# Hand-scheduled single-core kernel in five engine programs: layernorm, decayed linear attention in 128-token chunks, top-8 expert-bias FFN, gated residual

A Trainium2 kernel in raw Bass, reviewed for correctness before it was run.

## The reference

~~~python
import numpy as np
import jax
import jax.numpy as jnp
def _softmax(x, axis=-1):
    return jax.nn.softmax(x, axis=axis)
def _gelu(x):
    return jax.nn.gelu(x, approximate=True)
def _silu(x):
    return jax.nn.silu(x)
def _sigmoid(x):
    return jax.nn.sigmoid(x)
def _layernorm(x, axis=-1, eps=1e-05):
    m = jnp.mean(x, axis=axis, keepdims=True)
    v = jnp.var(x, axis=axis, keepdims=True)
    return (x - m) / jnp.sqrt(v + eps)
def _scatter_add(tgt, idx, src, axis=0):
    return tgt.at[idx].add(src)
def _segment_sum(src, seg, n):
    return jax.ops.segment_sum(src, seg, n)
kernel_name = 'mk_recurrent_d1_jaxref_r4_9e49bf'
def setup_inputs(seed: int=0):
    np.random.seed(seed)
    _w = jnp.asarray
    def _L0_attn_setup():
        import jax, jax.numpy as jnp
        import numpy as np
        B, N, H = (2, 1024, 512)
        NH, HD = (16, 128)
        BLK = 64
        EPS = 1e-06
        def _lightning_attn(x, slope_rate, w_qkv, w_gate, w_out, norm_w):
            b, n, _ = x.shape
            h, d = (NH, HD)
            nb = n // BLK
            qkv = jax.nn.silu(jnp.einsum('bnf,of->bno', x, w_qkv))
            qkv = qkv.reshape(b, n, h, 3 * d)
            q, k, v = jnp.split(qkv, 3, axis=-1)
            q = q.transpose(0, 2, 1, 3)
            k = k.transpose(0, 2, 1, 3)
            v = v.transpose(0, 2, 1, 3)
            s = slope_rate.astype(jnp.float32)
            arr = jnp.arange(1, BLK + 1, dtype=jnp.float32)
            q_decay = jnp.exp(-s * arr[:, None])
            k_decay = jnp.exp(-s * (BLK - arr)[:, None])
            idx = arr[:, None] - arr[None, :]
            diag_decay = jnp.where(idx >= 0, jnp.exp(-s * idx), 0.0)
            block_decay = jnp.exp(-s * BLK)
            qb = q.reshape(b, h, nb, BLK, d).transpose(2, 0, 1, 3, 4)
            kb = k.reshape(b, h, nb, BLK, d).transpose(2, 0, 1, 3, 4)
            vb = v.reshape(b, h, nb, BLK, d).transpose(2, 0, 1, 3, 4)
            def step(kv, blk):
                qi, ki, vi = blk
                o_inter = jnp.einsum('bhmd,bhde->bhme', qi * q_decay, kv)
                qk = jnp.einsum('bhmd,bhnd->bhmn', qi, ki) * diag_decay
                o_intra = jnp.einsum('bhmn,bhne->bhme', qk, vi)
                kv_new = block_decay * kv + jnp.einsum('bhmd,bhme->bhde', ki * k_decay, vi)
                return (kv_new, o_inter + o_intra)
            kv0 = jnp.zeros((b, h, d, d), dtype=jnp.float32)
            _, out = jax.lax.scan(step, kv0, (qb, kb, vb))
            out = out.transpose(1, 2, 0, 3, 4).reshape(b, h, n, d)
            out = out.transpose(0, 2, 1, 3).reshape(b, n, h * d)
            var = jnp.mean(out * out, axis=-1, keepdims=True)
            out = norm_w * (out * jax.lax.rsqrt(var + EPS))
            gate = jax.nn.sigmoid(jnp.einsum('bnf,of->bno', x, w_gate))
            return jnp.einsum('bno,fo->bnf', gate * out, w_out)
        key = jax.random.key(seed)
        ks = jax.random.split(key, 5)
        scale = 0.02
        x = jax.random.normal(ks[0], (B, N, H), dtype=jnp.float32)
        slopes = (1.0 / 2.0 ** (8.0 * np.arange(1, NH + 1) / NH)).astype(np.float32)
        slope_rate = jnp.asarray(slopes).reshape(NH, 1, 1)
        w_qkv = jax.random.normal(ks[1], (3 * NH * HD, H), dtype=jnp.float32) * scale
        w_gate = jax.random.normal(ks[2], (NH * HD, H), dtype=jnp.float32) * scale
        w_out = jax.random.normal(ks[3], (H, NH * HD), dtype=jnp.float32) * scale
        norm_w = jnp.ones((NH * HD,), dtype=jnp.float32)
        return {'hidden_states': x, 'slope_rate': slope_rate, 'w_qkv': w_qkv, 'w_gate': w_gate, 'w_out': w_out, 'norm_w': norm_w}
    _L0_attn_in = _L0_attn_setup()
    def _L0_ffn_setup():
        import jax, jax.numpy as jnp
        import numpy as np
        TOP_K = 8
        key = jax.random.key(seed)
        k1, k2, k3 = jax.random.split(key, 3)
        B, S, H, E = (4, 1024, 512, 64)
        hidden_states = jax.random.normal(k1, (B, S, H), dtype=jnp.float32)
        router_weight = jax.random.normal(k2, (E, H), dtype=jnp.float32)
        router_bias = jnp.zeros((E,), dtype=jnp.float32)
        expert_bias = jax.random.normal(k3, (E, H), dtype=jnp.float32) * 0.1
        return {'hidden_states': hidden_states, 'router_weight': router_weight, 'router_bias': router_bias, 'expert_bias': expert_bias}
    _L0_ffn_in = _L0_ffn_setup()
    _d = {'L0_attn_hidden_states': _L0_attn_in['hidden_states'], 'L0_attn_slope_rate': _L0_attn_in['slope_rate'], 'L0_attn_w_qkv': _L0_attn_in['w_qkv'], 'L0_attn_w_gate': _L0_attn_in['w_gate'], 'L0_attn_w_out': _L0_attn_in['w_out'], 'L0_attn_norm_w': _L0_attn_in['norm_w'], 'L0_ffn_router_weight': _L0_ffn_in['router_weight'], 'L0_ffn_router_bias': _L0_ffn_in['router_bias'], 'L0_ffn_expert_bias': _L0_ffn_in['expert_bias']}
    _x0 = _d['L0_attn_hidden_states']
    _d['L0_attn_hidden_states'] = jax.random.normal(jax.random.fold_in(jax.random.key(seed), 1), (4, 512, 512), dtype=_x0.dtype)
    del _x0
    return _d
def reference(L0_attn_hidden_states, L0_attn_slope_rate, L0_attn_w_qkv, L0_attn_w_gate, L0_attn_w_out, L0_attn_norm_w, L0_ffn_router_weight, L0_ffn_router_bias, L0_ffn_expert_bias):
    def _L0_attn_ref(hidden_states, slope_rate, w_qkv, w_gate, w_out, norm_w):
        import jax, jax.numpy as jnp
        import numpy as np
        B, N, H = (2, 1024, 512)
        NH, HD = (16, 128)
        BLK = 64
        EPS = 1e-06
        def _lightning_attn(x, slope_rate, w_qkv, w_gate, w_out, norm_w):
            b, n, _ = x.shape
            h, d = (NH, HD)
            nb = n // BLK
            qkv = jax.nn.silu(jnp.einsum('bnf,of->bno', x, w_qkv))
            qkv = qkv.reshape(b, n, h, 3 * d)
            q, k, v = jnp.split(qkv, 3, axis=-1)
            q = q.transpose(0, 2, 1, 3)
            k = k.transpose(0, 2, 1, 3)
            v = v.transpose(0, 2, 1, 3)
            s = slope_rate.astype(jnp.float32)
            arr = jnp.arange(1, BLK + 1, dtype=jnp.float32)
            q_decay = jnp.exp(-s * arr[:, None])
            k_decay = jnp.exp(-s * (BLK - arr)[:, None])
            idx = arr[:, None] - arr[None, :]
            diag_decay = jnp.where(idx >= 0, jnp.exp(-s * idx), 0.0)
            block_decay = jnp.exp(-s * BLK)
            qb = q.reshape(b, h, nb, BLK, d).transpose(2, 0, 1, 3, 4)
            kb = k.reshape(b, h, nb, BLK, d).transpose(2, 0, 1, 3, 4)
            vb = v.reshape(b, h, nb, BLK, d).transpose(2, 0, 1, 3, 4)
            def step(kv, blk):
                qi, ki, vi = blk
                o_inter = jnp.einsum('bhmd,bhde->bhme', qi * q_decay, kv)
                qk = jnp.einsum('bhmd,bhnd->bhmn', qi, ki) * diag_decay
                o_intra = jnp.einsum('bhmn,bhne->bhme', qk, vi)
                kv_new = block_decay * kv + jnp.einsum('bhmd,bhme->bhde', ki * k_decay, vi)
                return (kv_new, o_inter + o_intra)
            kv0 = jnp.zeros((b, h, d, d), dtype=jnp.float32)
            _, out = jax.lax.scan(step, kv0, (qb, kb, vb))
            out = out.transpose(1, 2, 0, 3, 4).reshape(b, h, n, d)
            out = out.transpose(0, 2, 1, 3).reshape(b, n, h * d)
            var = jnp.mean(out * out, axis=-1, keepdims=True)
            out = norm_w * (out * jax.lax.rsqrt(var + EPS))
            gate = jax.nn.sigmoid(jnp.einsum('bnf,of->bno', x, w_gate))
            return jnp.einsum('bno,fo->bnf', gate * out, w_out)
        return _lightning_attn(hidden_states, slope_rate, w_qkv, w_gate, w_out, norm_w)
    def _L0_ffn_ref(hidden_states, router_weight, router_bias, expert_bias):
        import jax, jax.numpy as jnp
        import numpy as np
        TOP_K = 8
        B, S, H = hidden_states.shape
        flat = hidden_states.reshape(B * S, H)
        logits = jnp.einsum('th,eh->te', flat, router_weight) + router_bias
        scores = jax.nn.softmax(logits, axis=-1)
        topk_w, topk_idx = jax.lax.top_k(scores, TOP_K)
        gathered_bias = expert_bias[topk_idx]
        out = flat * jnp.sum(topk_w, axis=-1, keepdims=True) + jnp.einsum('tk,tkh->th', topk_w, gathered_bias)
        return out.reshape(B, S, H)
    x = L0_attn_hidden_states
    xn = _layernorm(x, axis=-1)
    s = _L0_attn_ref(xn, L0_attn_slope_rate, L0_attn_w_qkv, L0_attn_w_gate, L0_attn_w_out, L0_attn_norm_w)
    g = _silu(_L0_ffn_ref(xn, L0_ffn_router_weight, L0_ffn_router_bias, L0_ffn_expert_bias))
    x = x + s * g
    return x
_drawn_inputs = setup_inputs
def setup_inputs(seed=0):
    import zlib
    import numpy as np
    out = dict(_drawn_inputs(seed))
    spreads = {'L0_attn_norm_w': (1.0, 0.2), 'L0_ffn_router_bias': (0.0, 0.1)}
    factors = {}
    for name, (base, spread) in spreads.items():
        noise = np.random.default_rng([zlib.crc32(name.encode()), seed]).standard_normal(out[name].shape)
        drawn = base * np.exp(spread * noise) if base else spread * noise
        out[name] = jnp.asarray(drawn.astype(out[name].dtype))
    for name, factor in factors.items():
        out[name] = (out[name] * factor).astype(out[name].dtype)
    return out
~~~

## The kernel

A first version; none has passed the check yet.

The kernel computes the whole layer in raw Bass. It records one instruction list per engine and orders the lists with counting semaphores. Projections and the router run as three-term split float32r matmuls, and attention keeps a decayed state over four chunks of 128 tokens. Each head pair's weights stream through a three-slot staging ring and serve two batches before the next pair arrives. Layernorm, FFN and RMS work is slotted into named points of the attention steps.

~~~python
from contextlib import ExitStack
import concourse.bass as bass
from concourse import mybir
F32 = mybir.dt.float32
F32R = mybir.dt.float32r
ALU = mybir.AluOpType
ACT = mybir.ActivationFunctionType
AX = mybir.AxisListType
NB = 4
T = 512
H = 512
NH = 16
HD = 128
NE = 64
C = 128
NPAIR = NH // 2
STEPS = 2 * NPAIR * 2
LN_EPS = 1e-5
RMS_EPS = 1e-6
def build(nc, x, wp, nw, slope, rw, rb, eb, out):
    def half(j):
        return j // 16
    def pair(j):
        return (j % 16) // 2
    def bl(j):
        return j % 2
    def batch(j):
        return 2 * half(j) + bl(j)
    def load(j):
        return j // 2
    with ExitStack() as ctx:
        def sb(name, shape, dt=F32):
            return ctx.enter_context(nc.sbuf_tensor(name, shape, dt))
        def pb(name):
            return ctx.enter_context(nc.psum_tensor(name, [128, 512], F32))
        def sem(name):
            return ctx.enter_context(nc.semaphore(name))
        XH = sb("XH", [128, 2, 4, T], F32R)
        XL = sb("XL", [128, 2, 4, T], F32R)
        WH = sb("WH", [128, 4, 1024], F32R)
        WL = sb("WL", [128, 4, 1024], F32R)
        OH = sb("OH", [128, 1024], F32R)
        OL = sb("OL", [128, 1024], F32R)
        STG = sb("STG", [128, 3, 1024])
        Y = sb("Y", [128, 2, 4, H])
        Q = sb("Q", [128, 2, T])
        K = sb("K", [128, 2, T])
        G = sb("G", [128, 2, T])
        V = sb("V", [128, 2, 4, 2 * HD])
        P = sb("P", [128, T])
        QD = sb("QD", [128, 3 * C])
        KD = sb("KD", [128, 3 * C])
        KV = sb("KV", [128, 3 * C])
        GF = sb("GF", [128, T])
        GH = sb("GH", [128, 2, T], F32R)
        GL = sb("GL", [128, 2, T], F32R)
        O2 = sb("O2", [128, T])
        SS = sb("SS", [128, 2, T])
        D = sb("D", [128, NH, C])
        QE = sb("QE", [128, NH, C])
        XG = sb("XG", [128, 3, 4, H])
        XF = sb("XF", [128, 2, H])
        RW = sb("RW", [128, 4, NE])
        RH = sb("RH", [128, 4, 128], F32R)
        RL = sb("RL", [128, 4, 128], F32R)
        RB = sb("RB", [NE, 1])
        EB = sb("EB", [NE, H])
        LG = sb("LG", [NE, T])
        WT = sb("WT", [NE, T])
        L = sb("L", [128, 4, NE])
        SC = sb("SC", [128, 4, NE])
        RP = sb("RP", [128, 4, NE])
        M8 = sb("M8", [128, 4, 8])
        mx = sb("mx", [128, 4])
        zs = sb("zs", [128, 4])
        rz = sb("rz", [128, 4])
        sw = sb("sw", [128, 4])
        ident = sb("ident", [128, 128])
        ones = sb("ones", [128, 1])
        half_ = sb("half_", [128, 4])
        ix = sb("ix", [128, C])
        iq = sb("iq", [128, C])
        ik = sb("ik", [128, 1])
        NW = sb("NW", [128, NH])
        SL = sb("SL", [128, NH])
        NS = sb("NS", [128, NH])
        KE = sb("KE", [128, NH])
        BE = sb("BE", [128, NH])
        st6 = sb("st6", [128, 4, 6])
        mv = sb("mv", [128, 4, 2])
        ve = sb("ve", [128, 4])
        rs = sb("rs", [128, 4])
        sv = sb("sv", [128, 4])
        rr = sb("rr", [128, 4])
        PB = [pb("PB0"), pb("PB1")]
        PS = pb("PS")
        PT = pb("PT")
        PO = pb("PO")
        PY = [pb("PY0"), pb("PY1")]
        PM = pb("PM")
        s_x = [sem(f"s_x{i}") for i in range(4)]
        s_xf = [sem(f"s_xf{i}") for i in range(2)]
        s_stg = [sem(f"s_stg{i}") for i in range(3)]
        s_sl = sem("s_sl")
        s_nw = sem("s_nw")
        s_rw = sem("s_rw")
        s_rb = sem("s_rb")
        s_eb = sem("s_eb")
        s_out = [sem(f"s_out{i}") for i in range(2)]
        s_dc = sem("s_dc")
        s_pc = sem("s_pc")
        s_ac = sem("s_ac")
        s_id = sem("s_id")
        s_ix = sem("s_ix")
        s_da = sem("s_da")
        s_de = sem("s_de")
        s_D = sem("s_D")
        s_qa = sem("s_qa")
        s_qe = sem("s_qe")
        s_ke = sem("s_ke")
        s_ve = sem("s_ve")
        s_rs = sem("s_rs")
        s_xn = sem("s_xn")
        s_xt = sem("s_xt")
        s_xh = sem("s_xh")
        s_xl = sem("s_xl")
        s_r = sem("s_r")
        s_lg = sem("s_lg")
        s_lb = sem("s_lb")
        s_lt = sem("s_lt")
        s_lm = sem("s_lm")
        s_le = sem("s_le")
        s_w = sem("s_w")
        s_wt = sem("s_wt")
        s_wc = sem("s_wc")
        s_f = sem("s_f")
        s_fa = sem("s_fa")
        s_fg = sem("s_fg")
        s_p = sem("s_p")
        s_e = sem("s_e")
        s_s = sem("s_s")
        s_t = sem("s_t")
        s_kd = sem("s_kd")
        s_u = sem("s_u")
        s_kv = sem("s_kv")
        s_pm = sem("s_pm")
        s_qd = sem("s_qd")
        s_o = sem("s_o")
        s_g = sem("s_g")
        s_gh = sem("s_gh")
        s_gl = sem("s_gl")
        s_sq = sem("s_sq")
        s_ss = sem("s_ss")
        s_wh = sem("s_wh")
        s_wl = sem("s_wl")
        s_w0 = sem("s_w0")
        s_y = sem("s_y")
        s_ya = sem("s_ya")
        s_sm = sem("s_sm")
        s_sv = sem("s_sv")
        s_rr = sem("s_rr")
        s_fo = sem("s_fo")
        s_z = sem("s_z")
        prog = {e: [] for e in ("pe", "act", "dve", "pool", "sp")}
        waited = {e: {} for e in prog}
        def do(e, f):
            prog[e].append(f)
        def wait(e, s, v):
            if v > waited[e].get(s.name, 0):
                waited[e][s.name] = v
                prog[e].append(lambda eng: eng.wait_ge(s, v))
        own = {"dve": [s_dc, 0], "pool": [s_pc, 0], "act": [s_ac, 0]}
        def chain(e, f):
            o = own[e]
            o[1] += 1
            do(e, lambda eng: f(eng).then_inc(o[0], 1))
            wait(e, o[0], o[1])
        def mm3(eng, o, ah, al, bh, bl_, first, last):
            eng.matmul(o, ah, bh, start=first, stop=False)
            eng.matmul(o, ah, bl_, start=False, stop=False)
            return eng.matmul(o, al, bh, start=False, stop=last)
        def f32(ap):
            return ap.bitcast(F32)
        def constants():
            do("act", lambda e: e.dma_start(SL[:, :], slope.partition_broadcast(128)).then_inc(s_sl, 16))
            do("act", lambda e: e.dma_start(NW[:, :], nw).then_inc(s_nw, 16))
            do("act", lambda e: e.dma_start(RW[:, :, :], rw).then_inc(s_rw, 16))
            do("act", lambda e: e.dma_start(RB[:, :], rb).then_inc(s_rb, 16))
            do("act", lambda e: e.dma_start(EB[:, :], eb).then_inc(s_eb, 16))
            do("pool", lambda e: e.iota(ix[:, :], [[1, C]], base=0, channel_multiplier=-1,
                                        allow_small_or_imprecise_dtypes=True).then_inc(s_pc, 1))
            do("pool", lambda e: e.memset(ident[:, :], 0.0).then_inc(s_pc, 1))
            own["pool"][1] += 2
            wait("pool", s_pc, 2)
            do("pool", lambda e: e.tensor_scalar(ix[:, :], ix[:, :], 0.0, None, ALU.max).then_inc(s_ix, 1))
            do("pool", lambda e: e.affine_select(out=ident[:, :], in_=ident[:, :], compare_op=ALU.not_equal,
                                                 fill=1.0, base=0, pattern=[[-1, 128]],
                                                 channel_multiplier=1).then_inc(s_id, 1))
            do("pool", lambda e: e.memset(half_[:, :], -0.5).then_inc(s_pc, 1))
            do("pool", lambda e: e.memset(ones[:, :], 1.0).then_inc(s_id, 1))
            do("pool", lambda e: e.memset(SS[:, 0, :], 0.0).then_inc(s_z, 1))
            do("pool", lambda e: e.memset(SS[:, 1, :], 0.0).then_inc(s_z, 1))
            do("pool", lambda e: e.iota(ik[:, :], [[0, 1]], base=C - 1, channel_multiplier=-1,
                                        allow_small_or_imprecise_dtypes=True).then_inc(s_ix, 1))
            do("pool", lambda e: e.iota(iq[:, :], [[1, C]], base=1, channel_multiplier=0,
                                        allow_small_or_imprecise_dtypes=True).then_inc(s_pc, 1))
            do("pool", lambda e: e.memset(f32(RH[:, :, :]), 0.0).then_inc(s_id, 1))
            do("pool", lambda e: e.memset(f32(RL[:, :, :]), 0.0).then_inc(s_id, 1))
            own["pool"][1] += 2
            wait("dve", s_sl, 16)
            chain("dve", lambda e: e.tensor_scalar(NS[:, :], SL[:, :], -1.0, None, ALU.mult))
            wait("dve", s_ix, 1)
            do("dve", lambda e: e.tensor_tensor(
                D[:, :, :], ix[:, :].unsqueeze(1).to_broadcast([128, NH, C]),
                NS[:, :].unsqueeze(2).to_broadcast([128, NH, C]), ALU.mult).then_inc(s_da, 1))
            wait("act", s_da, 1)
            do("act", lambda e: e.activation(D[:, :, :], D[:, :, :], ACT.Exp).then_inc(s_de, 1))
            wait("act", s_ix, 2)
            do("act", lambda e: e.activation(KE[:, :], NS[:, :], ACT.Exp, scale=ik[:, 0:1]).then_inc(s_ke, 1))
            do("act", lambda e: e.activation(BE[:, :], NS[:, :], ACT.Exp, scale=float(C)).then_inc(s_ke, 1))
        def constants2():
            wait("pool", s_pc, own["pool"][1])
            wait("pool", s_da, 1)
            do("pool", lambda e: e.tensor_tensor(
                QE[:, :, :], iq[:, :].unsqueeze(1).to_broadcast([128, NH, C]),
                NS[:, :].unsqueeze(2).to_broadcast([128, NH, C]), ALU.mult).then_inc(s_qa, 1))
            wait("pool", s_de, 1)
            do("pool", lambda e: e.affine_select(out=D[:, :, :], in_=D[:, :, :], compare_op=ALU.is_ge,
                                                 fill=0.0, base=0, pattern=[[0, NH], [1, C]],
                                                 channel_multiplier=-1).then_inc(s_D, 1))
            wait("act", s_qa, 1)
            do("act", lambda e: e.activation(QE[:, :, :], QE[:, :, :], ACT.Exp).then_inc(s_qe, 1))
        def router_parts():
            wait("dve", s_rw, 16)
            wait("dve", s_id, 4)
            chain("dve", lambda e: e.tensor_copy(RH[:, :, 0:NE], RW[:, :, :]))
            do("dve", lambda e: e.tensor_tensor(RL[:, :, 0:NE], RW[:, :, :], f32(RH[:, :, 0:NE]),
                                                ALU.subtract).then_inc(s_r, 1))
        def w_load(n):
            g, c = divmod(n, 5)
            if n >= 3:
                wait("sp", s_wl, n - 3)
            do("sp", lambda e: e.dma_start(STG[:, n % 3, :], wp[g % NPAIR, c]).then_inc(s_stg[n % 3], 16))
        def w_ready(e, n):
            wait(e, s_wh, n + 1)
            if n == 0:
                wait(e, s_w0, 1)
            else:
                wait(e, s_wl, n)
        def w_split(n):
            g, c = divmod(n, 5)
            src = STG[:, n % 3, :]
            wait("dve", s_stg[n % 3], 16 * (n // 3 + 1))
            hi, lo = (WH[:, c, :], WL[:, c, :]) if c < 4 else (OH[:, :], OL[:, :])
            if g:
                j = 2 * g - 1
                if c < 4:
                    wait("dve", s_p, 8 * j + 2 * c + 2)
                else:
                    wait("dve", s_y, 4 * (j + 1))
            if c == 4:
                wait("dve", s_nw, 16)
                p = g % NPAIR
                for r in range(2):
                    part = STG[:, n % 3, r * 512:(r + 1) * 512]
                    chain("dve", lambda e, part=part, r=r: e.tensor_scalar(
                        part, part, NW[:, 2 * p + r:2 * p + r + 1], None, ALU.mult))
            do("dve", lambda e: e.tensor_copy(hi, src).then_inc(s_wh, 1))
            if n == 0:
                wait("dve", s_wh, 1)
                do("dve", lambda e: e.tensor_tensor(lo, src, f32(hi), ALU.subtract).then_inc(s_w0, 1))
            else:
                wait("pool", s_wh, n + 1)
                do("pool", lambda e: e.tensor_tensor(lo, src, f32(hi), ALU.subtract).then_inc(s_wl, 1))
            if n + 3 < 5 * 16:
                w_load(n + 3)
        def x_load(b):
            if b == 3:
                wait("sp", s_fo, 4)
            for t in range(4):
                do("sp", lambda e, t=t: e.dma_start(XG[:, b % 3, t, :], x[b, t * 128:(t + 1) * 128, :])
                   .then_inc(s_x[t], 16))
        def norm(b):
            for t in range(4):
                wait("dve", s_x[t], 16 * (b + 1))
                do("dve", lambda e, t=t: e.bn_stats(st6[:, t, :], XG[:, b % 3, t, :]).then_inc(s_dc, 1))
                own["dve"][1] += 1
            wait("dve", s_dc, own["dve"][1])
            for t in range(4):
                do("dve", lambda e, t=t: e.bn_aggr(mv[:, t, :], st6[:, t, :]).then_inc(s_dc, 1))
                own["dve"][1] += 1
            wait("dve", s_dc, own["dve"][1])
            do("dve", lambda e: e.tensor_scalar(ve[:, :], mv[:, :, 1], LN_EPS, None, ALU.add).then_inc(s_ve, 1))
            wait("pool", s_ve, b + 1)
            do("pool", lambda e: e.tensor_tensor(rs[:, :], ve[:, :], half_[:, :], ALU.pow).then_inc(s_rs, 1))
            wait("dve", s_rs, b + 1)
            for t in range(4):
                xt = XG[:, b % 3, t, :]
                do("dve", lambda e, t=t, xt=xt: e.tensor_scalar(
                    xt, xt, mv[:, t, 0:1], rs[:, t:t + 1], ALU.subtract, ALU.mult).then_inc(s_xn, 1))
        pm_read = [None]
        def pm_free():
            if pm_read[0] is not None:
                wait("pe", *pm_read[0])
        def turn(b, t, bank):
            n = 4 * b + t + 1
            wait("pe", s_id, 1)
            wait("pe", s_xn, n)
            if bank is PM:
                pm_free()
                pm_read[0] = (s_xl, n)
            def pe(e):
                for a in range(4):
                    i = e.transpose(bank[:, a * 128:(a + 1) * 128],
                                    XG[:, b % 3, t, a * 128:(a + 1) * 128], ident[:, :])
                i.then_inc(s_xt, 1)
            do("pe", pe)
            src = bank[:, :].rearrange("p (a n) -> p a n", a=4)
            dh = XH[:, b % 2, :, t * 128:(t + 1) * 128]
            dl = XL[:, b % 2, :, t * 128:(t + 1) * 128]
            wait("act", s_xt, n)
            do("act", lambda e: e.activation(dh, src, ACT.Copy).then_inc(s_xh, 1))
            wait("dve", s_xh, n)
            do("dve", lambda e: e.tensor_tensor(dl, src, f32(dh), ALU.subtract).then_inc(s_xl, 1))
        def ffn_logits(b):
            wait("pe", s_r, 1)
            wait("pe", s_xl, 4 * b + 4)
            pm_free()
            pm_read[0] = (s_lb, b + 1)
            def pe(e):
                for a in range(4):
                    i = mm3(e, PM[:, :], RH[:, a, :], RL[:, a, :], XH[:, b % 2, a, :], XL[:, b % 2, a, :],
                            a == 0, a == 3)
                i.then_inc(s_lg, 1)
            do("pe", pe)
            wait("act", s_lg, b + 1)
            wait("act", s_rb, 16)
            do("act", lambda e: e.activation(LG[:, :], PM[0:NE, :], ACT.Identity, bias=RB[:, 0:1])
               .then_inc(s_lb, 1))
        def ffn_top(b):
            wait("pe", s_lb, b + 1)
            pm_free()
            pm_read[0] = (s_lm, b + 1)
            def pe(e):
                for t in range(4):
                    i = e.transpose(PM[:, t * NE:(t + 1) * NE], LG[:, t * 128:(t + 1) * 128],
                                    ident[0:NE, 0:NE])
                i.then_inc(s_lt, 1)
            do("pe", pe)
            src = PM[:, 0:4 * NE].rearrange("p (t e) -> p t e", t=4)
            wait("dve", s_lt, b + 1)
            chain("dve", lambda e: e.tensor_reduce(mx[:, :], src, AX.X, ALU.max))
            do("dve", lambda e: e.tensor_tensor(L[:, :, :], src, mx[:, :].unsqueeze(2).to_broadcast([128, 4, NE]),
                                                ALU.subtract).then_inc(s_lm, 1))
            wait("act", s_lm, b + 1)
            do("act", lambda e: e.activation(L[:, :, :], L[:, :, :], ACT.Exp).then_inc(s_le, 1))
            wait("dve", s_le, b + 1)
            chain("dve", lambda e: e.tensor_reduce(zs[:, :], L[:, :, :], AX.X, ALU.add))
            chain("dve", lambda e: e.reciprocal(rz[:, :], zs[:, :]))
            chain("dve", lambda e: e.tensor_tensor(SC[:, :, :], L[:, :, :],
                                                   rz[:, :].unsqueeze(2).to_broadcast([128, 4, NE]), ALU.mult))
            for t in range(4):
                do("dve", lambda e, t=t: e.max(M8[:, t, :], SC[:, t, :]).then_inc(s_dc, 1))
                own["dve"][1] += 1
            wait("dve", s_dc, own["dve"][1])
            for t in range(4):
                do("dve", lambda e, t=t: e.match_replace(RP[:, t, :], M8[:, t, :], SC[:, t, :], 0.0)
                   .then_inc(s_dc, 1))
                own["dve"][1] += 1
            chain("dve", lambda e: e.tensor_reduce(sw[:, :], M8[:, :, :], AX.X, ALU.add))
            do("dve", lambda e: e.tensor_tensor(SC[:, :, :], SC[:, :, :], RP[:, :, :], ALU.subtract)
               .then_inc(s_w, 1))
        def ffn_turn(b):
            wait("pe", s_w, b + 1)
            pm_free()
            pm_read[0] = (s_wc, b + 1)
            def pe(e):
                for t in range(4):
                    i = e.transpose(PM[0:NE, t * 128:(t + 1) * 128], SC[:, t, :], ident[:, :])
                i.then_inc(s_wt, 1)
            do("pe", pe)
            wait("act", s_wt, b + 1)
            do("act", lambda e: e.activation(WT[:, :], PM[0:NE, :], ACT.Copy).then_inc(s_wc, 1))
        def ffn_out(b, t):
            n = 4 * b + t + 1
            wait("pe", s_wc, b + 1)
            wait("pe", s_eb, 16)
            pm_free()
            pm_read[0] = (s_fa, n)
            do("pe", lambda e: e.matmul(PM[:, :], WT[:, t * 128:(t + 1) * 128], EB[:, :], start=True, stop=True)
               .then_inc(s_f, 1))
            xt = XG[:, b % 3, t, :]
            wait("dve", s_f, n)
            do("dve", lambda e: e.scalar_tensor_tensor(xt, xt, sw[:, t:t + 1], PM[:, :], ALU.mult, ALU.add)
               .then_inc(s_fa, 1))
            wait("act", s_fa, n)
            do("act", lambda e: e.activation(xt, xt, ACT.Silu).then_inc(s_fg, 1))
        def project(j, k):
            n = 8 * j + k
            b = batch(j)
            bank = PB[n % 2]
            if k == 0:
                wait("pe", s_xl, 4 * b + 4)
            w_ready("pe", 5 * load(j) + k // 2)
            wait("pe", s_e, n - 1)
            xh, xl = XH[:, bl(j)], XL[:, bl(j)]
            def pe(e):
                if k in (2, 3):
                    for tt in range(2):
                        t = 2 * (k - 2) + tt
                        for a in range(4):
                            s = slice(t * 128, (t + 1) * 128)
                            i = mm3(e, bank[:, tt * 256:(tt + 1) * 256], xh[:, a, s], xl[:, a, s],
                                    WH[:, 1, a * 256:(a + 1) * 256], WL[:, 1, a * 256:(a + 1) * 256],
                                    a == 0, a == 3)
                else:
                    for a in range(4):
                        s = slice((k % 2) * 512 + a * 128, (k % 2) * 512 + (a + 1) * 128)
                        i = mm3(e, bank[:, :], WH[:, k // 2, s], WL[:, k // 2, s], xh[:, a, :], xl[:, a, :],
                                a == 0, a == 3)
                i.then_inc(s_p, 1)
            do("pe", pe)
            wait("act", s_p, n + 1)
            r = int(k in (4, 5, 7))
            i = 2 * (j - 1) + r
            func = ACT.Silu
            if k in (0, 4):
                dst = Q[:, r, :]
                wait("act", s_s, i + 1)
                wait("act", s_qd, i + 1)
            elif k in (1, 5):
                dst = K[:, r, :]
                wait("act", s_t, i + 1)
            elif k in (2, 3):
                dst = V[:, j % 2, 2 * (k - 2):2 * (k - 2) + 2, :]
                wait("act", s_o, 2 * j - 2)
            else:
                dst = G[:, r, :]
                func = ACT.Sigmoid
                wait("act", s_g, i + 1)
            src = bank[:, :].rearrange("p (a n) -> p a n", a=2) if k in (2, 3) else bank[:, :]
            do("act", lambda e: e.activation(dst, src, func).then_inc(s_e, 1))
        def head(i):
            j, r = divmod(i, 2)
            return j, r, 2 * pair(j) + r
        def scores(i):
            j, r, h = head(i)
            wait("pe", s_e, 8 * j + 4 * r + 2)
            wait("pe", s_pm, i)
            def pe(e):
                for c in range(4):
                    s = slice(c * C, (c + 1) * C)
                    m = e.matmul(PS[:, s], K[:, r, s], Q[:, r, s], start=True, stop=True)
                m.then_inc(s_s, 1)
            do("pe", pe)
            wait("pe", s_kv, 3 * i)
            wait("pe", s_id, 1)
            def pe2(e):
                for c in range(3):
                    s = slice(c * C, (c + 1) * C)
                    m = e.transpose(PT[:, s], K[:, r, s], ident[:, :])
                m.then_inc(s_t, 1)
            do("pe", pe2)
            wait("dve", s_s, i + 1)
            wait("dve", s_D, 1)
            do("dve", lambda e: e.tensor_tensor(
                P[:, :].rearrange("p (c m) -> p c m", c=4), PS[:, :].rearrange("p (c m) -> p c m", c=4),
                D[:, h, :].unsqueeze(1).to_broadcast([128, 4, C]), ALU.mult).then_inc(s_pm, 1))
            wait("act", s_t, i + 1)
            wait("act", s_ke, 1)
            do("act", lambda e: e.activation(KD[:, :], PT[:, 0:3 * C], ACT.Copy, scale=KE[:, h:h + 1])
               .then_inc(s_kd, 1))
        def queries(i):
            j, r, h = head(i)
            wait("pool", s_e, 8 * j + 4 * r + 1)
            wait("pool", s_o, i)
            wait("pool", s_qe, 1)
            do("pool", lambda e: e.tensor_tensor(
                QD[:, :].rearrange("p (c m) -> p c m", c=3),
                Q[:, r, C:4 * C].rearrange("p (c m) -> p c m", c=3),
                QE[:, h, :].unsqueeze(1).to_broadcast([128, 3, C]), ALU.mult).then_inc(s_qd, 1))
        def states(i):
            j, r, h = head(i)
            wait("pe", s_kd, i + 1)
            wait("pe", s_e, 8 * j + 4)
            def pe(e):
                for c in range(3):
                    s = slice(c * C, (c + 1) * C)
                    m = e.matmul(PT[:, s], KD[:, s], V[:, j % 2, c, r * HD:(r + 1) * HD], start=True, stop=True)
                m.then_inc(s_u, 1)
            do("pe", pe)
            wait("dve", s_u, i + 1)
            wait("dve", s_ke, 2)
            do("dve", lambda e: e.tensor_copy(KV[:, 0:C], PT[:, 0:C]).then_inc(s_kv, 1))
            for c in (1, 2):
                wait("dve", s_kv, 3 * i + c)
                do("dve", lambda e, c=c: e.scalar_tensor_tensor(
                    KV[:, c * C:(c + 1) * C], KV[:, (c - 1) * C:c * C], BE[:, h:h + 1],
                    PT[:, c * C:(c + 1) * C], ALU.mult, ALU.add).then_inc(s_kv, 1))
        def outputs(i):
            j, r, h = head(i)
            wait("pe", s_pm, i + 1)
            wait("pe", s_kv, 3 * i + 3)
            wait("pe", s_qd, i + 1)
            wait("pe", s_sq, i)
            def pe(e):
                for c in range(4):
                    s = slice(c * C, (c + 1) * C)
                    m = e.matmul(PO[:, s], V[:, j % 2, c, r * HD:(r + 1) * HD], P[:, s],
                                 start=True, stop=(c == 0))
                    if c:
                        u = slice((c - 1) * C, c * C)
                        m = e.matmul(PO[:, s], KV[:, u], QD[:, u], start=False, stop=True)
                m.then_inc(s_o, 1)
            do("pe", pe)
            wait("dve", s_o, i + 1)
            wait("dve", s_e, 8 * j + 7 + r)
            wait("dve", s_y, 4 * j)
            do("dve", lambda e: e.tensor_tensor(GF[:, :], PO[:, :], G[:, r, :], ALU.mult).then_inc(s_g, 1))
            wait("dve", s_g, i + 1)
            do("dve", lambda e: e.tensor_copy(GH[:, r, :], GF[:, :]).then_inc(s_gh, 1))
            wait("dve", s_gh, i + 1)
            do("dve", lambda e: e.tensor_tensor(GL[:, r, :], GF[:, :], f32(GH[:, r, :]), ALU.subtract)
               .then_inc(s_gl, 1))
            wait("act", s_g, i + 1)
            wait("act", s_ss, i)
            do("act", lambda e: e.activation(O2[:, :], PO[:, :], ACT.Square).then_inc(s_sq, 1))
            wait("pool", s_sq, i + 1)
            wait("pool", s_z, 2 + max(0, batch(j) - 1))
            wait("pool", s_ss, i)
            do("pool", lambda e: e.tensor_tensor(SS[:, bl(j), :], SS[:, bl(j), :], O2[:, :], ALU.add)
               .then_inc(s_ss, 1))
        def ypart(j, t):
            n = 4 * j + t + 1
            bank = PY[n % 2]
            wait("pe", s_gl, 2 * j + 2)
            w_ready("pe", 5 * load(j) + 4)
            wait("pe", s_ya, n - 2)
            def pe(e):
                s = slice(t * 128, (t + 1) * 128)
                for r in range(2):
                    o = slice(r * 512, (r + 1) * 512)
                    i = mm3(e, bank[:, :], GH[:, r, s], GL[:, r, s], OH[:, o], OL[:, o], r == 0, r == 1)
                i.then_inc(s_y, 1)
            do("pe", pe)
            dst = Y[:, bl(j), t, :]
            wait("dve", s_y, n)
            if pair(j) == 0:
                do("dve", lambda e: e.tensor_copy(dst, bank[:, :]).then_inc(s_ya, 1))
            else:
                wait("dve", s_ya, n - 8)
                do("dve", lambda e: e.tensor_tensor(dst, dst, bank[:, :], ALU.add).then_inc(s_ya, 1))
        def rms(j):
            b = batch(j)
            wait("pe", s_ss, 2 * j + 2)
            wait("pe", s_id, 2)
            pm_free()
            pm_read[0] = (s_sv, b + 1)
            def pe(e):
                for t in range(4):
                    i = e.matmul(PM[:, t:t + 1], SS[:, bl(j), t * 128:(t + 1) * 128], ones[:, 0:1],
                                 start=True, stop=True)
                i.then_inc(s_sm, 1)
            do("pe", pe)
            wait("dve", s_sm, b + 1)
            do("dve", lambda e: e.tensor_scalar(sv[:, :], PM[:, 0:4], 1.0 / (NH * HD), RMS_EPS,
                                                ALU.mult, ALU.add).then_inc(s_sv, 1))
            wait("pool", s_sv, b + 1)
            do("pool", lambda e: e.tensor_tensor(rr[:, :], sv[:, :], half_[:, :], ALU.pow).then_inc(s_rr, 1))
            if b < 2:
                do("pool", lambda e: e.memset(SS[:, bl(j), :], 0.0).then_inc(s_z, 1))
        def xf_load(m):
            b, t = divmod(m, 4)
            if m >= 2:
                wait("sp", s_out[m % 2], 16 * (m // 2))
            do("sp", lambda e: e.dma_start(XF[:, m % 2, :], x[b, t * 128:(t + 1) * 128, :])
               .then_inc(s_xf[m % 2], 16))
        def final(j, t):
            b = batch(j)
            m = 4 * b + t
            y = Y[:, bl(j), t, :]
            wait("dve", s_rr, b + 1)
            wait("dve", s_fg, m + 1)
            wait("dve", s_ya, 4 * j + t + 1)
            chain("dve", lambda e: e.scalar_tensor_tensor(y, y, rr[:, t:t + 1], XG[:, b % 3, t, :],
                                                          ALU.mult, ALU.mult))
            wait("dve", s_xf[m % 2], 16 * (m // 2 + 1))
            do("dve", lambda e: e.tensor_tensor(XF[:, m % 2, :], XF[:, m % 2, :], y, ALU.add).then_inc(s_fo, 1))
            wait("sp", s_fo, m + 1)
            do("sp", lambda e: e.dma_start(out[b, t * 128:(t + 1) * 128, :], XF[:, m % 2, :])
               .then_inc(s_out[m % 2], 16))
        x_load(0)
        w_load(0)
        constants()
        w_load(1)
        w_load(2)
        norm(0)
        w_split(0)
        for t in range(4):
            turn(0, t, [PM, PY[0], PY[1], PO][t])
        constants2()
        w_split(1)
        x_load(1)
        router_parts()
        extra = {}
        def at(j, point, f, *a):
            extra.setdefault((j, point), []).append((f, a))
        for g in range(16):
            if g == 0:
                at(0, "A", w_split, 2)
                at(0, "B", w_split, 3)
                at(0, "C", w_split, 4)
            else:
                j = 2 * g - 1
                at(j, "C", w_split, 5 * g)
                at(j, "E", w_split, 5 * g + 1)
                at(j, "G", w_split, 5 * g + 2)
                at(j + 1, "A", w_split, 5 * g + 3)
                at(j + 1, "G", w_split, 5 * g + 4)
        for b, j in ((1, 0), (2, 15), (3, 16)):
            if b > 1:
                at(j - 1 if b == 2 else j - 1, "H", x_load, b)
            at(j, "C" if b == 1 else "A", norm, b)
            for t, point in enumerate("DEFG" if b == 1 else "BCEF"):
                at(j, point, turn, b, t, PM)
        for b, j in ((0, 2), (1, 4), (2, 18), (3, 20)):
            at(j, "A", ffn_logits, b)
            at(j, "C", ffn_top, b)
            at(j, "F", ffn_turn, b)
            at(j, "G", ffn_out, b, 0)
            at(j, "H", ffn_out, b, 1)
            at(j + 1, "A", ffn_out, b, 2)
            at(j + 1, "B", ffn_out, b, 3)
        ends = {14: 15, 15: 16, 30: 31, 31: 32}
        for jl, j in ends.items():
            at(j, "D", rms, jl)
        def point(j, p):
            for f, a in extra.get((j, p), ()):
                f(*a)
        def yparts(j, ts):
            if j < 0:
                return
            for t in ts:
                m = 4 * batch(j) + t
                if j in ends:
                    xf_load(m)
                ypart(j, t)
            if j in ends:
                for t in ts:
                    final(j, t)
        for j in range(STEPS + 1):
            i0, i1 = 2 * j, 2 * j - 1
            more = j < STEPS
            if more:
                project(j, 0)
            if j:
                scores(i1)
            point(j, "A")
            if more:
                project(j, 1)
            if j:
                states(i1)
            point(j, "B")
            if more:
                project(j, 2)
            if j:
                outputs(i1)
            if more:
                queries(i0)
            point(j, "C")
            if more:
                project(j, 3)
            point(j, "D")
            if more:
                project(j, 4)
            yparts(j - 1, (0, 1))
            if more:
                scores(i0)
            point(j, "E")
            if more:
                project(j, 5)
            yparts(j - 1, (2, 3))
            if more:
                states(i0)
            point(j, "F")
            if more:
                project(j, 6)
                outputs(i0)
            point(j, "G")
            if more:
                project(j, 7)
                queries(i0 + 1)
            point(j, "H")
        for s in s_out:
            wait("sp", s, 16 * 8)
        with nc.Block() as block:
            @block.tensor
            def _(eng):
                for f in prog["pe"]:
                    f(eng)
            @block.scalar
            def _(eng):
                for f in prog["act"]:
                    f(eng)
            @block.vector
            def _(eng):
                for f in prog["dve"]:
                    f(eng)
            @block.gpsimd
            def _(eng):
                for f in prog["pool"]:
                    f(eng)
            @block.sync
            def _(eng):
                for f in prog["sp"]:
                    f(eng)
def layout(a):
    import numpy as np
    def tiles(w):
        return w.T.reshape(4, 128, w.shape[0]).transpose(1, 0, 2).reshape(128, -1)
    qkv, gate, wo = (np.asarray(a[f"L0_attn_w_{n}"]) for n in ("qkv", "gate", "out"))
    heads = qkv.reshape(NH, 3, HD, H)
    wp = np.empty((NPAIR, 5, 128, 1024), qkv.dtype)
    for p in range(NPAIR):
        h0, h1 = 2 * p, 2 * p + 1
        wp[p, 0] = np.concatenate([tiles(heads[h0, 0]), tiles(heads[h0, 1])], 1)
        wp[p, 1] = tiles(np.concatenate([heads[h0, 2], heads[h1, 2]], 0))
        wp[p, 2] = np.concatenate([tiles(heads[h1, 0]), tiles(heads[h1, 1])], 1)
        wp[p, 3] = np.concatenate([tiles(gate[h * HD:(h + 1) * HD]) for h in (h0, h1)], 1)
        wp[p, 4] = np.concatenate([wo[:, h * HD:(h + 1) * HD].T for h in (h0, h1)], 1)
    return {
        "x": np.asarray(a["L0_attn_hidden_states"]),
        "wp": wp,
        "nw": np.asarray(a["L0_attn_norm_w"]).reshape(NH, HD).T,
        "slope": np.asarray(a["L0_attn_slope_rate"]).reshape(NH),
        "rw": np.asarray(a["L0_ffn_router_weight"]).T.reshape(4, 128, NE).transpose(1, 0, 2),
        "rb": np.asarray(a["L0_ffn_router_bias"]).reshape(NE, 1),
        "eb": np.asarray(a["L0_ffn_expert_bias"]),
    }
def kernel(**inputs):
    import numpy as np
    import concourse.bacc as bacc
    from concourse.bass_utils import run_bass_kernel_spmd
    nc = bacc.Bacc("TRN2", target_bir_lowering=False, num_devices=1)
    arrays, args = {}, []
    for name, a in layout(inputs).items():
        arrays[f"in_{name}"] = a = np.ascontiguousarray(a)
        args.append(nc.dram_tensor(f"in_{name}", a.shape, mybir.dt.from_np(a.dtype), kind="ExternalInput").ap())
    out = nc.dram_tensor("out_0", (NB, T, H), F32, kind="ExternalOutput").ap()
    build(nc, *args, out)
    r = run_bass_kernel_spmd(nc, [arrays], core_ids=[0])
    return r.results[0]["out_0"]
~~~

## The check

The check is the build for the chip, then a run in the instruction-level simulator with its race detector on. The run must end, and the outputs must be finite and agree with the reference within bounds. The ways it can end:

A. it passes
B. a data race: two accesses to the same memory (SBUF, PSUM or DRAM) that nothing orders, a PSUM bank conflict among them
C. a semaphore race: a wait that different increments can meet, or an increment or clear that is not ordered with a wait and can change what the wait sees
D. deadlock or hang: instructions wait on each other for ever, whether the build finds the cycle, the simulator stops, or the run times out
E. NaN or inf turns up in an output or on the way
F. wrong values: finite, but they differ from the reference by more than the check allows
G. a read of memory that was never written or still holds another tile's data, or an access out of bounds
H. the build refuses the kernel: no space, an operand or instruction that the hardware rules do not allow, or a check of the builder such as low-precision accumulation
I. the chip stops the program with an error

## The review, before the run

**Space.** The SBUF tensors sum to about 207.6 kB per partition, under the roughly 208 KiB (212,992 bytes) usable. The eight PSUM tensors take the eight banks. About 70 semaphores are used.

**Staging ring `STG` (least trusted).** Load `n` writes slot `n % 3`. It may start only once split `n-3` has read that slot. The guard is `if n >= 3: wait("sp", s_wl, n - 3)`.
- Split 0 is special: its low part runs on the Vector engine and signals `s_w0`. `s_wl` therefore reaches `n` after split `n`, for n ≥ 1 only.
- From load 4 onward the count is right. Load 4 waits for `s_wl >= 1`, load 5 for 2, and so on.
- For load 3 the call is `wait("sp", s_wl, 0)`. The helper emits only `if v > waited[e].get(s.name, 0)`, and 0 > 0 is false, so no wait is emitted.
- `w_ready` treats `n == 0` separately with `s_w0`; `w_load` has no such case.

SP's list opens with four x loads, then loads 0, 1, 2 and 3, with no wait anywhere. Loads 0 and 3 both write `STG[:, 0, :]`. Nothing orders those writes, since the Trainium skill's "DMA: Bandwidth & Descriptors" page says two DMAs through one queue are not ordered.

Load 3 is also unordered against the Vector reads in `w_split(0)`, `tensor_copy(hi, src)` and the subtract. Those come only after all of `norm(0)`, so load 3 can land before chunk 0 is read.

Both loads add 16 to `s_stg[0]`, so `wait("dve", s_stg[0], 16)` can be met by a mixture. That is a semaphore race as well. The overlapping writes should be seen before the Vector engine reaches that wait.

**`half_` on Pool.** The memset of `half_` raises `s_pc` to 3. `norm(0)` then reads it in the `ALU.pow` on Pool after waiting only for `s_ve`. Pool's `wait("pool", s_pc, 4)` is emitted later, in `constants2`. Vector has seen only `s_ix >= 1`, which precedes this memset, so no semaphore covers this same-engine read. This is a second possible data race if the detector requires same-engine waits.

**Checked and found safe.**
- `PB`: `wait("pe", s_e, n - 1)` covers the evacuation two projections back.
- `PS`, `PT` and `PO`: guarded by `s_pm`, `s_kd`/`s_kv` and `s_sq`. ACT's Square waits for `s_g`, so Vector and Scalar never read `PO` together.
- `PY`: `s_ya >= n-2`. Its first use as a transpose bank is closed by `s_xl >= 4`.
- `PM`: every user goes through `pm_free`.
- `Q`, `K`, `V`, `G`: the waits name the previous user of the slot. For example, `s_o >= 2j-2` covers heads up to 2j-3 for V's two slots.
- `WH`/`WL`: `s_p >= 8j + 2c + 2` is exactly the last projection using chunk c. `OH`/`OL` use `s_y >= 4(j+1)`.
- `x_load(1)` follows load 4's `s_wl` wait, which comes after norm(0) consumed `s_x`. `x_load(3)` waits for `s_fo >= 4`.
- `SS`: the re-zeroing counts on `s_z` are 2, 2, 3, 4 for the four batches. Each `s_out` ends at 128.
- No wait cycle was found: each wait traced names work emitted earlier or at the same point.
- Accumulation groups within one bank run one after another, so clearing the bank's written bits harms no open sum.

**Mathematics.** `KE = exp(-s(127-p))`, `QE = exp(-s(m+1))` and the masked `D` give the reference's total decay with chunk 128. Norm weights fold into the output weights, and `rr` applies per token. The `RH`/`RL` padding columns are zeroed.

**Build.** The float32 memset view of float32r `RH`, Pool `pow`, and `Copy` with a pointer scale are the unusual operands. None is clearly illegal.

Chances: A 4%, B 66%, C 15%, D 2%, E 1%, F 2%, G 1%, H 8%, I 1%.

Forecast: B

## The result

The version failed with a data race.

~~~text
RaceCondition: Single-core race (core 0)
WRITE(STG) without proper synchronization with prior op WRITE(STG) that updates s_stg0 to 16, but this WRITE only waited on s_stg0 >= 0. Both are SDMA packets (numbered per (queue, engine) ring, over the whole run, in the order their producers registered them): prior is packets on HWDGE queue of SP (qSPDynamicHW) engines 0,1,2,3,4,5,6,7,8,9,10,11,12,13,14,15 (#4 on engine 0); current is packets on HWDGE queue of SP (qSPDynamicHW) engines 0,1,2,3,4,5,6,7,8,9,10,11,12,13,14,15 (#7 on engine 0): same ring (engine 0), but no packet from #4 up to (not including) #7 carries DMB or WB, and a bit on t [cut]
Prior Instruction I-10527 :  SP DMACopy out=[dt.float32@STG_set:[[3072, 128], [1, 1024]]] in=[dt.float32@in_wp_set:[[1024, 128], [1, 1024]]] queue=qSPDynamicHW mode=Copy oob_is_err=True cce_op=AluOpType.bypass single_packet=False ant_dge_precooked=True  update:S[s_stg0]+=16
Current Instruction I-10530 :  SP DMACopy out=[dt.float32@STG_set:[[3072, 128], [1, 1024]]] in=[dt.float32@in_wp_set+393216:[[1024, 128], [1, 1024]]] queue=qSPDynamicHW mode=Copy oob_is_err=True cce_op=AluOpType.bypass single_packet=False ant_dge_precooked=True  update:S[s_stg0]+=16
~~~

## The repair

A later version passed the same check. Against the failing version:

~~~diff
--- before.py
+++ after.py
@@ -238,7 +238,9 @@
                                                 ALU.subtract).then_inc(s_r, 1))
         def w_load(n):
             g, c = divmod(n, 5)
-            if n >= 3:
+            if n == 3:
+                wait("sp", s_w0, 1)
+            elif n > 3:
                 wait("sp", s_wl, n - 3)
             do("sp", lambda e: e.dma_start(STG[:, n % 3, :], wp[g % NPAIR, c]).then_inc(s_stg[n % 3], 16))
         def w_ready(e, n):
@@ -291,6 +293,7 @@
                 own["dve"][1] += 1
             wait("dve", s_dc, own["dve"][1])
             do("dve", lambda e: e.tensor_scalar(ve[:, :], mv[:, :, 1], LN_EPS, None, ALU.add).then_inc(s_ve, 1))
+            wait("pool", s_pc, 4)
             wait("pool", s_ve, b + 1)
             do("pool", lambda e: e.tensor_tensor(rs[:, :], ve[:, :], half_[:, :], ALU.pow).then_inc(s_rs, 1))
             wait("dve", s_rs, b + 1)
~~~

## Which parts matter

Each of these was run through the same check:

- only the part of the repair at lines 241 to 241 (from `if n >= 3:`) of the failing version: failed with a data race ("RaceCondition: Single-core race (core 0) / READ(half_) without proper synchronization with prior op WRITE(half_) which is Pool instruction #10, but this READ is only synchronized with Pool instructions through #8. / Prior Instruction I-9946 :  PL Memset out=[dt.float32@half__set:[[4, 128], [1, 4]]] mode=Const constant=3204448256  update:S[s_pc]++1")
- only the part of the repair at lines 294 to 294 (from `wait("pool", s_ve, b + 1)`) of the failing version: failed with a data race, as before

## Why

**The first fault.** The staging ring `STG` has three slots, and `w_load(n)` writes slot `n % 3`. Its guard is `if n >= 3:` with `wait("sp", s_wl, n - 3)`, which should hold load `n` until split `n - 3` has read the slot.

Split 0 is a special case. Its low part runs on the Vector engine and raises `s_w0`; only splits 1 and up raise `s_wl`. After split `n`, `s_wl` therefore stands at `n`, and load 4 correctly asks for 1, load 5 for 2.

Load 3 asks for `s_wl >= 0`. The helper drops that, because `if v > waited[e].get(s.name, 0)` is `0 > 0`. Even if emitted, a wait for 0 would hold nothing.

**How the message follows.** SP's list opens with the four loads of `x_load(0)`, then weight loads 0, 1, 2 and 3, with no wait between them. Counted from zero these are DMAs 0 to 3 and 4 to 7, which fits the message's `#4` and `#7`.

The current instruction reads at offset 393216, which is 3 × 128 × 1024. That is `wp[0, 3]`, so it is load 3. The prior instruction reads at offset 0, so it is load 0. Both write the first slot and both add 16 to `s_stg0`. The report "only waited on s_stg0 >= 0" is the missing wait.

The same gap left load 3 unordered against the Vector reads of chunk 0 in `w_split(0)`. It also let `wait("dve", s_stg[0], 16)` be met by a mixture of two loads.

**The second fault.** On Pool, `memset(half_[:, :], -0.5)` raises `s_pc` to 3. `norm(0)` then reads `half_` in the `ALU.pow` after waiting only for `s_ve`. The Vector work behind `s_ve` had waited for `s_ix >= 1`, raised by the `tensor_scalar` on `ix`. In Pool's list the `affine_select` comes next and the `half_` memset after it. That two-instruction distance fits "through #8" against "#10". The constant 3204448256 is the bit pattern of -0.5.

**The repair.** `if n == 3: wait("sp", s_w0, 1)` cures the first fault. `s_w0` is raised by the last Vector read of chunk 0. That read follows the `tensor_copy` through `s_wh` and follows load 0 through `s_stg[0] >= 16`. One wait thus orders write after write and write after read, and it makes the count on `s_stg[0]` unambiguous. The `elif n > 3` branch leaves loads 4 and up as they were.

`wait("pool", s_pc, 4)` removes the second report. All four increments of `s_pc` come from `constants()`, so 4 proves that the memset has completed. The later wait for the same value in `constants2` is then dropped by the helper, harmlessly, because Pool has already passed it.

**What the runs decide.** With only the `w_load` change, the check failed on `half_`. With only the `s_pc` wait, it failed with a data race as before. Each part is necessary, and the version with both passed; neither part of the repair is idle.

**Not settled.** No run shows what values the failing version would have produced. A report for load 3 against the Vector reads of `STG` was not shown. It follows from the code only.

## On a chip

The `STG` fault can do harm on a chip: the Trainium skill's "DMA: Bandwidth & Descriptors" page says DMAs on one queue are not ordered by it, and by the code load 3 could replace all or part of chunk 0 before the Vector engine reads it, giving wrong weights without an error; how often is not run. For `half_` harm is not shown: the skill's "GPSIMD Engine Reference" warns of partitions that a different core wrote, while here, by its partition mapping, each core reads what it wrote itself.

## The review in hindsight

The review was right in letter and cause. The deciding step was putting n = 3 into the guard and then into the helper: "The helper emits only `if v > waited[e].get(s.name, 0)`, and 0 > 0 is false, so no wait is emitted." It then laid out SP's list, "four x loads, then loads 0, 1, 2 and 3, with no wait anywhere", which fits the packet numbers in the tool's message.

Comparing `w_load` with `w_ready`, which does handle `n == 0` through `s_w0`, located the missing case that the repair adds.

It also named the `half_` read as a second possible race, conditional on "if the detector requires same-engine waits". The run with only the `w_load` change confirmed it. The review's remark that Vector had seen only `s_ix >= 1` fits the tool's "through #8".

It kept a semaphore race as the runner-up because both loads feed `s_stg[0]`, and argued that the overlapping writes would be seen first. The tool did report those writes. No real flaw shows in the steps that mattered.

## What to carry to other kernels

When one trip of a ring signals a different semaphore from the rest, check every consumer of the count at that trip, and put the first reuse of each slot through the formula: a wait for 0 orders nothing. Two loads into one slot, issued one after another on one queue, are not ordered by that queue, so reuse of a slot that compute engines read needs a wait that follows both the earlier load and its readers. This race detector also wanted a completion wait between a Pool write and a later Pool read of the same bytes, as the `half_` run shows. After finding one race, look for the next, since the tool's first message may hide another.
